# A change to a kernel

A Trainium2 kernel in raw Bass. Each change is traced through the code before it is run; then its result is given, and at the end why.

## The inputs

From the reference program:

~~~python
kernel_name = 'mk_dlrm_tower_d1_rec_r8_9a555a'
~~~

The reference program's inputs, by name, type and shape:

~~~text
r_dense_x: float32 [512, 128]
ids: int32 [512, 26]
tbl_0: float32 [125000, 128]
tbl_1: float32 [1000, 128]
tbl_2: float32 [12500, 128]
tbl_3: float32 [12500, 128]
tbl_4: float32 [1250, 128]
tbl_5: float32 [1000, 128]
tbl_6: float32 [1250, 128]
tbl_7: float32 [12500, 128]
tbl_8: float32 [1000, 128]
tbl_9: float32 [1000, 128]
tbl_10: float32 [1000, 128]
tbl_11: float32 [1250, 128]
tbl_12: float32 [1000, 128]
tbl_13: float32 [1000, 128]
tbl_14: float32 [1000, 128]
tbl_15: float32 [12500, 128]
tbl_16: float32 [1000, 128]
tbl_17: float32 [12500, 128]
tbl_18: float32 [1250, 128]
tbl_19: float32 [1000, 128]
tbl_20: float32 [1250, 128]
tbl_21: float32 [12500, 128]
tbl_22: float32 [12500, 128]
tbl_23: float32 [1250, 128]
tbl_24: float32 [1250, 128]
tbl_25: float32 [1000, 128]
W_top1: float32 [479, 512]
b_top1: float32 [512]
W_top2: float32 [512, 256]
b_top2: float32 [256]
W_top3: float32 [256, 1]
~~~

## The kernel

This version passes the check below.

~~~python
from contextlib import ExitStack
import concourse.bass as bass
from concourse import mybir
P = 128
B = 512
D = 128
NTAB = 26
F = NTAB + 1
DENSE = NTAB
PAIRS = F * (F - 1) // 2
N1, N2 = 512, 256
TILES = B // P
S = 32
SLOTS = P // S
BANK = 512
HALF = S // 2
C1, C2 = N1 // P, N2 // P
LOOKUP = [1, 5, 8, 9, 10, 12, 13, 14, 16, 19, 25]
NL = len(LOOKUP)
FULL = 9
LATER_T = 1
VOC = 1000
VC = 8
VK = VOC // VC
VM = VK // 16 * 16
VD = 3
ACHUNKS = [2] * NL
ABEFORE = [sum(ACHUNKS[:_k]) for _k in range(NL + 1)]
AWAY = 2
RAW = 3
WARM = 12
ROWB = 3
RUN = 4
GATHER = [f for f in range(NTAB) if f not in LOOKUP] + LOOKUP[FULL:]
NGA = len(GATHER)
ORDER = GATHER + LOOKUP[:FULL] + [DENSE]
SLOT_OF = {f: n for n, f in enumerate(ORDER)}
GROUPS = [[4, 4, 4, 3, 2], [4, 4, 4, 3], [4, 4, 4, 3], [4, 4, 4, 2, 1]]
GROUP_AT = [(_t, _g, sum(GROUPS[_t][:_g]), _m) for _t in range(TILES) for _g, _m in enumerate(GROUPS[_t])]
FIRST = [sum(len(_g) for _g in GROUPS[:_t]) for _t in range(TILES + 1)]
GROUPS_AFTER = {1: [0], 2: [1], 3: [2], 4: [3, 4], 6: [5], 7: [6], 8: [7]}
def first_tile(k):
    return 0 if k < FULL else LATER_T
FI = F - 1
GSIZE = [3, 3, 3, 3, 3, 3, 4, 4]
GFROM = [sum(GSIZE[:_g]) for _g in range(len(GSIZE))]
GPITCH = [_a + _m for _a, _m in zip(GFROM, GSIZE)]
GAT = [sum(_m * _p for _m, _p in zip(GSIZE[:_g], GPITCH)) for _g in range(len(GSIZE) + 1)]
ZC = 3
ZK = GAT[-1] // ZC
assert ZK * ZC == GAT[-1] and ZK <= P and sum(GSIZE) == FI
AHALF = 5
JHALF = GFROM[AHALF]
def pair_rows():
    row = {(a, b): a * (2 * F - a - 1) // 2 + b - a - 1 for a in range(F) for b in range(a + 1, F)}
    out = [None] * (ZC * P)
    for g, size in enumerate(GSIZE):
        for m in range(size):
            j = GFROM[g] + m + 1
            for i in range(j):
                c, n = divmod(GAT[g] + m * GPITCH[g] + i, ZK)
                out[c * P + n] = row[tuple(sorted((ORDER[i], ORDER[j])))]
    return out
def build(nc, denseT_in, ids, ids_lookup, tables, W1, W2, b1, b2w3_in, y):
    fp32 = mybir.dt.float32
    fp32r = mybir.dt.float32r
    u32 = mybir.dt.uint32
    i32 = mybir.dt.int32
    i16 = mybir.dt.int16
    ALU = mybir.AluOpType
    ACT = mybir.ActivationFunctionType
    with ExitStack() as ctx:
        def sb(name, shape, dt=fp32):
            return ctx.enter_context(nc.sbuf_tensor(name, shape, dt))
        def ps(name, shape):
            return ctx.enter_context(nc.psum_tensor(name, shape, fp32))
        def sem(name):
            return ctx.enter_context(nc.semaphore(name))
        ids_sb = sb("ids_sb", [P, TILES, NTAB], i32)
        ids_bc = sb("ids_bc", [P, NL, B], i16)
        rows = sb("rows", [P, ROWB, NGA, D])
        ident = sb("ident", [P, P])
        ident_r = sb("ident_r", [P, P], fp32r)
        vnr_i = sb("vnr_i", [P, VC], i32)
        vnr = sb("vnr", [P, VC])
        table_raw = sb("table_raw", [VK, RAW, VC, D])
        table_hi = sb("table_hi", [VK, 2, VC, D], fp32r)
        table_lo = sb("table_lo", [VK, 2, VC, D], fp32r)
        onehot = sb("onehot", [VK, 2, VC, B], fp32r)
        away = sb("away", [VK, 2, AWAY, B])
        featT = sb("featT", [P, TILES, P // RUN, F, RUN])
        denseT = sb("denseT", [P, TILES, P])
        gramT = sb("gramT", [P, FI, S])
        z = sb("z", [P, 2, GAT[-1]])
        zT = sb("zT", [P, ZC, 2, P])
        w1 = sb("w1", [P, ZC + 1, N1])
        w2 = sb("w2", [P, C1, N2])
        b1c = sb("b1c", [P, C1])
        b2w3 = sb("b2w3", [P, 2, N2])
        h1T = sb("h1T", [P, 2, C1, P])
        h2b = sb("h2b", [P, N2])
        h2w = sb("h2w", [P, N2])
        y_sb = sb("y_sb", [P, TILES])
        ps_tp = [ps(f"ps_tp{i}", [P, 4, P]) for i in range(2)]
        ps_gram = ps("ps_gram", [P, 2, BANK])
        ps_z = ps("ps_z", [P, BANK // P, P])
        ps_h1 = [ps(f"ps_h1{i}", [P, TILES, P]) for i in range(2)]
        ps_h2_bank = ps("ps_h2", [P, BANK])
        vnr_ps = ps_h1[1][0:VK, 0, 0:VC]
        last_z = [ps_tp[0][:, 0, :], ps_z[:, 1, :], ps_gram[:, 0, 0:P]]
        ps_h2 = [ps_h2_bank[:, 0:N2]] * (TILES - 1) + [ps_tp[1][:, 0:2, :].rearrange("p a b -> p (a b)")]
        later_bank = [ps_h2_bank, ps_z[:, :, :].rearrange("d c p -> d (c p)")]
        table_bank = [ps_gram[:, k % 2, :] for k in range(FULL)] + later_bank
        ids_in = sem("ids_in")
        bc_in = [sem(f"bc_in_{i}") for i in range(3)]
        dense_in = sem("dense_in")
        dense_used = sem("dense_used")
        w1_in = sem("w1_in")
        w2_in = sem("w2_in")
        small_in = sem("small_in")
        raw_in = [sem(f"raw_in_{i}") for i in range(RAW)]
        ident_zero = sem("ident_zero")
        ident_ready = sem("ident_ready")
        ident_r_ready = sem("ident_r_ready")
        vnr_ready = sem("vnr_ready")
        vnr_copied = sem("vnr_copied")
        rows_in = [[sem(f"rows_in_{t}_{g}") for g in range(len(GROUPS[t]))] for t in range(TILES)]
        hi_done = sem("hi_done")
        lo_done = sem("lo_done")
        onehot_dve = sem("onehot_dve")
        away_done = sem("away_done")
        warm_done = sem("warm_done")
        onehot_act = sem("onehot_act")
        table_done = sem("table_done")
        table_used = sem("table_used")
        group_done = sem("group_done")
        group_used = sem("group_used")
        gram_done = sem("gram_done")
        gramT_done = sem("gramT_done")
        z_done = sem("z_done")
        z_act = sem("z_act")
        ztp_done = sem("ztp_done")
        zT_done = sem("zT_done")
        ztp_last = sem("ztp_last")
        zT_act = sem("zT_act")
        zT_dve = sem("zT_dve")
        h1_done = sem("h1_done")
        h1_relu = sem("h1_relu")
        h2_done = sem("h2_done")
        h2_biased = sem("h2_biased")
        y_ready = sem("y_ready")
        y_out = sem("y_out")
        def square(g):
            return gramT[:, GFROM[g]:GFROM[g] + GSIZE[g], 0:GPITCH[g]]
        def packed(t, g):
            return z[:, t % 2, GAT[g]:GAT[g + 1]].rearrange("p (j i) -> p j i", i=GPITCH[g])
        def bc_ready(k):
            return bc_in[min(k, 2)], 16
        block = ctx.enter_context(nc.Block())
        @block.sync
        def _(sp):
            def load_table(k):
                src = tables[LOOKUP[k]].rearrange("(k c) d -> k c d", c=VC)
                if k >= RAW:
                    sp.wait_ge(hi_done, k - RAW + 1)
                    sp.wait_ge(lo_done, k - RAW + 1)
                sp.dma_start(table_raw[0:VM, k % RAW], src[0:VM]).then_inc(raw_in[k % RAW], 16)
                sp.dma_start(table_raw[VM:VK, k % RAW], src[VM:VK]).then_inc(raw_in[k % RAW], 16)
            def spread_ids(a, b, sem):
                sp.dma_start(ids_bc[:, a:b, :].rearrange("p k b -> p (k b)"),
                             ids_lookup[:, a * B:b * B].broadcast_to([P, (b - a) * B])).then_inc(sem, 16)
            def load_w1(c):
                sp.dma_start(w1[:, c, :], W1[:, c, :]).then_inc(w1_in, 16)
            def load_w2(c):
                sp.dma_start(w2[:, 2 * c:2 * c + 2, :], W2[:, 2 * c:2 * c + 2, :]).then_inc(w2_in, 16)
            sp.dma_start(ids_sb[:, :, :], ids.rearrange("(p t) f -> p t f", t=TILES)).then_inc(ids_in, 16)
            spread_ids(0, 1, bc_in[0])
            load_table(0)
            spread_ids(1, 2, bc_in[1])
            load_table(1)
            spread_ids(2, NL, bc_in[2])
            load_table(2)
            sp.dma_start(denseT[:, :, :], denseT_in.rearrange("d (t p) -> d t p", p=P)).then_inc(dense_in, 16)
            for c in range(ZC + 1):
                load_table(RAW + c)
                load_w1(c)
            for c in range(C1 // 2):
                load_table(RAW + ZC + 1 + c)
                load_w2(c)
            sp.dma_start(b1c[:, :], b1).then_inc(small_in, 16)
            sp.dma_start(b2w3[:, :, :].rearrange("p a n -> p (a n)"), b2w3_in.broadcast_to([P, 2 * N2])).then_inc(small_in, 16)
            for k in range(RAW + ZC + 1 + C1 // 2, NL):
                load_table(k)
            sp.wait_ge(y_ready, TILES)
            with nc.allow_non_contiguous_dma(reason="four results of a sample row are 16 bytes"):
                sp.dma_start(y.rearrange("(p t) o -> p (t o)", t=TILES), y_sb[:, :]).then_inc(y_out, 16)
            sp.wait_ge(y_out, 16)
        @block.gpsimd
        def _(pool):
            nc.gpsimd.memset(ident[:, :], 0.0).then_inc(ident_zero, 1)
            nc.gpsimd.iota(vnr_i[:, :], pattern=[[1, VC]], base=0, channel_multiplier=VC).then_inc(vnr_ready, 1)
            pool.wait_ge(ident_zero, 1)
            nc.gpsimd.affine_select(out=ident[:, :], in_=ident[:, :], compare_op=ALU.not_equal, fill=1.0,
                                    base=0, pattern=[[-1, P]], channel_multiplier=1).then_inc(ident_ready, 1)
            pool.wait_ge(ids_in, 16)
            for t in range(TILES):
                if t >= ROWB:
                    pool.wait_ge(group_done, FIRST[t - ROWB + 1])
                for g, count in enumerate(GROUPS[t]):
                    at = sum(GROUPS[t][:g])
                    for n in range(at, at + count):
                        f = GATHER[n]
                        nc.gpsimd.indirect_dma_start(
                            out=rows[:, t % ROWB, n, :], out_offset=None, in_=tables[f],
                            in_offset=bass.IndirectOffsetOnAxis(ap=ids_sb[:, t, f:f + 1].bitcast(u32), axis=0),
                        ).then_inc(rows_in[t][g], 16)
        @block.tensor
        def _(pe):
            h2_thirds = ps_h2_bank[:, :].rearrange("p (c n) -> p c n", n=P)
            def keep_busy(count, bank=ps_z):
                for _ in range(count):
                    nc.tensor.matmul(bank[:, 0:ZC, :], ident_r[:, :],
                                     ident_r[:, :].rearrange("k (o p) -> k o p", o=1).broadcast_to([P, ZC, P]),
                                     start=True, stop=True)
            def lookup(k):
                if 2 <= k < FULL:
                    pe.wait_ge(table_used, k - 1)
                elif k == FULL + 1:
                    pe.wait_ge(zT_done, 1)
                at = first_tile(k) * P
                pe.wait_ge(hi_done, k + 1)
                for n in range(2 * VC):
                    part, c = (n // VC, n % VC) if k == 0 else (n % 2, n // 2)
                    if c in (0, VD) and part == 0:
                        pe.wait_ge(onehot_dve, 2 * k + c // VD + 1)
                    if c >= VC - ACHUNKS[k] and part == 0:
                        pe.wait_ge(onehot_act, ABEFORE[k + 1] - VC + c + 1)
                    if n == (VC if k == 0 else 1):
                        pe.wait_ge(lo_done, k + 1)
                    last = nc.tensor.matmul(table_bank[k][:, at:B], (table_hi, table_lo)[part][:, k % 2, c, :],
                                            onehot[:, k % 2, c, at:B], start=n == 0, stop=n == 2 * VC - 1)
                last.then_inc(table_done, 1)
            def transpose_group(n):
                t, g, at, m = GROUP_AT[n]
                if n >= 2:
                    pe.wait_ge(group_used, n - 1)
                pe.wait_ge(rows_in[t][g], 16 * m)
                for k in range(m):
                    last = nc.tensor.transpose(ps_tp[n % 2][:, k, :], rows[:, t % ROWB, at + k, :], ident[:, :])
                last.then_inc(group_done, 1)
            def gram(t, bank):
                if bank == 0:
                    pe.wait_ge(group_used, FIRST[t + 1])
                    pe.wait_ge(table_used, FULL if t < LATER_T else NL)
                    pe.wait_ge(dense_used, 1)
                    if t >= 1:
                        pe.wait_ge(gramT_done, t)
                for k in range(HALF):
                    for s in range(SLOTS):
                        p = s * S + bank * HALF + k
                        last = nc.tensor.matmul(ps_gram[s * S:s * S + FI, bank, k * FI:(k + 1) * FI], featT[:, t, p // RUN, 0:FI, p % RUN],
                                                featT[:, t, p // RUN, 1:F, p % RUN], start=True, stop=True, tile_position=(0, s * S))
                last.then_inc(gram_done, 1)
            def transpose_z(t):
                pe.wait_ge(z_done, t + 1)
                if t == 1:
                    pe.wait_ge(table_used, NL)
                if t >= 1:
                    pe.wait_ge(zT_done, t)
                for c in range(ZC):
                    last = nc.tensor.transpose(ps_z[0:ZK, c, :], z[:, t % 2, c * ZK:(c + 1) * ZK], ident[:, :])
                last.then_inc(ztp_done, 1)
            def transpose_last_z(c):
                t = TILES - 1
                if c == 0:
                    pe.wait_ge(z_act, AHALF)
                else:
                    pe.wait_ge(z_done, t + c)
                if c == 1:
                    pe.wait_ge(zT_done, t)
                nc.tensor.transpose(last_z[c][0:ZK], z[:, t % 2, c * ZK:(c + 1) * ZK], ident[:, :]).then_inc(ztp_last, 1)
            def layer1_dense(t, half):
                if t == 0:
                    pe.wait_ge(w1_in, 16 * (ZC + 1))
                    if half == 1:
                        pe.wait_ge(table_done, NL)
                else:
                    pe.wait_ge(h1_relu, C1 * (t - 1) + C1 // 2 * (half + 1))
                for n in range(C1 // 2):
                    m = slice((half * C1 // 2 + n) * P, (half * C1 // 2 + n + 1) * P)
                    nc.tensor.matmul(ps_h1[half][:, n, :], w1[:, ZC, m], denseT[:, t, :], start=n == 0, stop=False)
            def layer1_pairs(t, half, c):
                for n in range(C1 // 2):
                    m = slice((half * C1 // 2 + n) * P, (half * C1 // 2 + n + 1) * P)
                    last = nc.tensor.matmul(ps_h1[half][:, n, :], w1[0:ZK, c, m], zT[0:ZK, c, t % 2, :],
                                            start=False, stop=n == C1 // 2 - 1 and c == ZC - 1)
                if c == ZC - 1:
                    last.then_inc(h1_done, 1)
            def dense(t):
                layer1_dense(t, 0)
                layer1_dense(t, 1)
            def pairs(t, half):
                pe.wait_ge(zT_done, t + 1)
                for c in range(ZC):
                    layer1_pairs(t, half, c)
            def layer2(t):
                if t == 0:
                    pe.wait_ge(w2_in, 16 * C1 // 2)
                    pe.wait_ge(table_used, FULL + 1)
                elif t < TILES - 1:
                    pe.wait_ge(y_ready, t)
                else:
                    pe.wait_ge(group_used, FIRST[TILES])
                    nc.tensor.matmul(ps_h2[t], ident[:, :], b2w3[:, 0, :], start=True, stop=False)
                for c in range(C1):
                    pe.wait_ge(h1_relu, C1 * t + c + 1)
                    last = nc.tensor.matmul(ps_h2[t], h1T[:, t % 2, c, :], w2[:, c, :],
                                            start=c == 0 and t < TILES - 1, stop=c == C1 - 1)
                last.then_inc(h2_done, 1)
            pe.wait_ge(ident_r_ready, 1)
            keep_busy(WARM)
            pe.wait_ge(ident_ready, 1)
            for k in range(FULL):
                lookup(k)
                for n in GROUPS_AFTER.get(k, []):
                    transpose_group(n)
            gram(0, 0)
            lookup(FULL)
            transpose_group(FIRST[2] - 1)
            gram(0, 1)
            layer1_dense(0, 0)
            transpose_group(FIRST[2])
            transpose_z(0)
            pairs(0, 0)
            transpose_group(FIRST[2] + 1)
            lookup(FULL + 1)
            layer1_dense(0, 1)
            pairs(0, 1)
            gram(1, 0)
            layer2(0)
            transpose_group(FIRST[2] + 2)
            dense(1)
            gram(1, 1)
            transpose_group(FIRST[2] + 3)
            transpose_z(1)
            transpose_group(FIRST[3])
            pairs(1, 0)
            pairs(1, 1)
            gram(2, 0)
            layer2(1)
            transpose_group(FIRST[3] + 1)
            gram(2, 1)
            dense(2)
            transpose_z(2)
            transpose_group(FIRST[3] + 2)
            pairs(2, 0)
            pairs(2, 1)
            transpose_group(FIRST[3] + 3)
            layer2(2)
            dense(3)
            pe.wait_ge(y_ready, TILES - 1)
            keep_busy(4, h2_thirds)
            transpose_group(FIRST[3] + 4)
            t = TILES - 1
            gram(t, 0)
            gram(t, 1)
            keep_busy(6, h2_thirds)
            for c in range(ZC):
                transpose_last_z(c)
                if c == 1:
                    pe.wait_ge(zT_act, 1)
                    layer1_pairs(t, 0, 0)
                    layer1_pairs(t, 1, 0)
            for c in range(1, ZC):
                pe.wait_ge(zT_dve, c)
                for half in range(2):
                    layer1_pairs(t, half, c)
            layer2(t)
        @block.scalar
        def _(act):
            def split_hi(k):
                act.wait_ge(raw_in[k % RAW], 32 * (k // RAW + 1))
                if k >= 2:
                    act.wait_ge(table_done, k - 1)
                nc.scalar.copy(table_hi[:, k % 2], table_raw[:, k % RAW]).then_inc(hi_done, 1)
            def write_away(k):
                act.wait_ge(*bc_ready(k))
                if k >= 2:
                    act.wait_ge(onehot_act, ABEFORE[k - 1])
                at = first_tile(k) * P
                for a in range(ACHUNKS[k]):
                    c = VC - ACHUNKS[k] + a
                    nc.scalar.activation(away[:, k % 2, a, at:B], ids_bc[0:VK, k, at:B], ACT.Abs,
                                         scale=-1.0, bias=vnr[0:VK, c:c + 1]).then_inc(away_done, 1)
            def write_onehot(k):
                if k >= 2:
                    act.wait_ge(table_done, k - 1)
                at = first_tile(k) * P
                for a in range(ACHUNKS[k]):
                    act.wait_ge(away_done, ABEFORE[k] + a + 1)
                    nc.scalar.activation(onehot[:, k % 2, VC - ACHUNKS[k] + a, at:B], away[:, k % 2, a, at:B], ACT.Relu,
                                         scale=-1.0, bias=1.0).then_inc(onehot_act, 1)
            def copy_table(k):
                t = first_tile(k)
                act.wait_ge(table_done, k + 1)
                nc.scalar.copy(featT[:, t:TILES, :, SLOT_OF[LOOKUP[k]], :].rearrange("d t p r -> d (t p) r"),
                               table_bank[k][:, t * P:B].rearrange("d (p r) -> d p r", r=RUN)).then_inc(table_used, 1)
            def copy_dense():
                act.wait_ge(dense_in, 16)
                nc.scalar.copy(featT[:, :, :, SLOT_OF[DENSE], :].rearrange("d t p r -> d (t p) r"),
                               denseT[:, :, :].rearrange("d t (p r) -> d (t p) r", r=RUN)).then_inc(dense_used, 1)
            def copy_group(n):
                t, g, at, m = GROUP_AT[n]
                act.wait_ge(group_done, n + 1)
                nc.scalar.copy(featT[:, t, :, at:at + m, :].rearrange("d p f r -> d f p r"),
                               ps_tp[n % 2][:, 0:m, :].rearrange("d f (p r) -> d f p r", r=RUN)).then_inc(group_used, 1)
            def relu1(t, half):
                if t == 0:
                    act.wait_ge(small_in, 32)
                act.wait_ge(h1_done, 2 * t + half + 1)
                for n in range(half * C1 // 2, (half + 1) * C1 // 2):
                    nc.scalar.activation(h1T[:, t % 2, n, :], ps_h1[n // 2][:, n % 2, :], ACT.Relu,
                                         bias=b1c[:, n:n + 1]).then_inc(h1_relu, 1)
            act.wait_ge(vnr_copied, 1)
            nc.scalar.activation(away[:, 0, 0, 0:VC], vnr[0:VK, :], ACT.Abs).then_inc(warm_done, 1)
            act.wait_ge(warm_done, 1)
            write_away(0)
            split_hi(0)
            write_onehot(0)
            write_away(1)
            split_hi(1)
            for k in range(1, FULL):
                write_onehot(k)
                if k == 2:
                    copy_dense()
                write_away(k + 1)
                split_hi(k + 1)
                copy_table(k - 1)
                for n in GROUPS_AFTER.get(k - 1, []):
                    copy_group(n)
            write_onehot(FULL)
            copy_table(FULL - 1)
            for n in GROUPS_AFTER[FULL - 1]:
                copy_group(n)
            write_away(FULL + 1)
            split_hi(FULL + 1)
            write_onehot(FULL + 1)
            copy_table(FULL)
            copy_group(FIRST[2] - 1)
            copy_group(FIRST[2])
            relu1(0, 0)
            copy_group(FIRST[2] + 1)
            copy_table(FULL + 1)
            relu1(0, 1)
            copy_group(FIRST[2] + 2)
            copy_group(FIRST[2] + 3)
            copy_group(FIRST[3])
            relu1(1, 0)
            relu1(1, 1)
            copy_group(FIRST[3] + 1)
            copy_group(FIRST[3] + 2)
            relu1(2, 0)
            relu1(2, 1)
            copy_group(FIRST[3] + 3)
            copy_group(FIRST[3] + 4)
            t = TILES - 1
            act.wait_ge(gramT_done, t + 1)
            act.wait_ge(ztp_done, t - 1)
            for g in range(AHALF):
                nc.scalar.copy(packed(t, g), square(g)).then_inc(z_act, 1)
            act.wait_ge(ztp_last, 1)
            act.wait_ge(h1_done, 2 * (t - 1))
            nc.scalar.copy(zT[0:ZK, 0, t % 2, :], last_z[0][0:ZK]).then_inc(zT_act, 1)
            relu1(t, 0)
            relu1(t, 1)
        @block.vector
        def _(dve):
            def split_lo(k):
                dve.wait_ge(hi_done, k + 1)
                if k >= 2:
                    dve.wait_ge(table_done, k - 1)
                nc.vector.tensor_tensor(table_lo[:, k % 2], table_raw[:, k % RAW], table_hi[:, k % 2].bitcast(fp32),
                                        ALU.subtract).then_inc(lo_done, 1)
            def write_onehot(k, c):
                dve.wait_ge(*bc_ready(k))
                if k >= 2:
                    dve.wait_ge(table_done, k - 1)
                at = first_tile(k) * P
                end = VD if c == 0 else VC - ACHUNKS[k]
                part = [VK, end - c, B - at]
                nc.vector.tensor_tensor(
                    onehot[:, k % 2, c:end, at:B],
                    ids_bc[0:VK, k, at:B].rearrange("k (o b) -> k o b", o=1).broadcast_to(part),
                    vnr_ps[:, c:end].rearrange("k (c o) -> k c o", o=1).broadcast_to(part),
                    ALU.is_equal).then_inc(onehot_dve, 1)
            def table(k):
                write_onehot(k, 0)
                split_lo(k)
                write_onehot(k, VD)
            def transpose_gram(t, low=0, high=FI):
                dve.wait_ge(gram_done, 2 * (t + 1))
                if t >= 1:
                    dve.wait_ge(z_done, t)
                nc.vector.transpose(gramT[:, low:high, :],
                                    ps_gram[:, :, 0:HALF * FI].rearrange("p b (q j) -> p j b q", j=FI)[:, low:high]
                                    ).then_inc(gramT_done, 1)
            def pack_pairs(t, groups=range(len(GSIZE))):
                dve.wait_ge(gramT_done, min(t, TILES - 1) + (2 if t == TILES - 1 else 1))
                if t >= 2:
                    dve.wait_ge(ztp_done, t - 1)
                for g in groups:
                    last = nc.vector.tensor_copy(packed(t, g), square(g))
                last.then_inc(z_done, 1)
            def copy_zT(t):
                dve.wait_ge(ztp_done, t + 1)
                if t >= 2:
                    dve.wait_ge(h1_done, 2 * (t - 1))
                nc.vector.tensor_copy(zT[0:ZK, :, t % 2, :], ps_z[0:ZK, 0:ZC, :]).then_inc(zT_done, 1)
            def copy_last_zT(c):
                t = TILES - 1
                dve.wait_ge(ztp_last, c + 1)
                dve.wait_ge(h1_done, 2 * (t - 1))
                nc.vector.tensor_copy(zT[0:ZK, c, t % 2, :], last_z[c][0:ZK]).then_inc(zT_dve, 1)
            def finish(t):
                dve.wait_ge(h2_done, t + 1)
                if t == 0:
                    dve.wait_ge(small_in, 32)
                src = ps_h2[t]
                if t < TILES - 1:
                    if t >= 1:
                        dve.wait_ge(y_ready, t)
                    nc.vector.tensor_tensor(h2b[:, :], ps_h2[t], b2w3[:, 0, :], ALU.add).then_inc(h2_biased, 1)
                    dve.wait_ge(h2_biased, t + 1)
                    src = h2b[:, :]
                nc.vector.scalar_tensor_tensor(h2w[:, :], src, 0.0, b2w3[:, 1, :], op0=ALU.max, op1=ALU.mult,
                                               accum_out=y_sb[:, t:t + 1]).then_inc(y_ready, 1)
            dve.wait_ge(vnr_ready, 1)
            nc.vector.tensor_copy(vnr[:, :], vnr_i[:, :]).then_inc(vnr_copied, 1)
            nc.vector.tensor_copy(vnr_ps, vnr_i[0:VK, :]).then_inc(vnr_copied, 1)
            dve.wait_ge(ident_ready, 1)
            nc.vector.tensor_copy(ident_r[:, :], ident[:, :]).then_inc(ident_r_ready, 1)
            dve.wait_ge(vnr_copied, 2)
            write_onehot(0, 0)
            write_onehot(0, VD)
            split_lo(0)
            for k in range(1, FULL + 1):
                table(k)
            transpose_gram(0)
            pack_pairs(0)
            copy_zT(0)
            table(FULL + 1)
            finish(0)
            transpose_gram(1)
            pack_pairs(1)
            copy_zT(1)
            finish(1)
            transpose_gram(2)
            pack_pairs(2)
            copy_zT(2)
            finish(2)
            transpose_gram(TILES - 1, 0, JHALF)
            transpose_gram(TILES - 1, JHALF, FI)
            pack_pairs(TILES - 1, range(AHALF, AHALF + 2))
            pack_pairs(TILES - 1, range(AHALF + 2, len(GSIZE)))
            copy_last_zT(1)
            copy_last_zT(2)
            finish(TILES - 1)
_INS = ["denseT", "ids", "ids_lookup"] + [f"tbl_{i}" for i in range(NTAB)] + ["W1", "W2", "b1", "b2w3"]
def kernel(**inputs):
    import numpy as _np
    import concourse.bacc as _bacc
    from concourse import mybir as _mybir
    from concourse.bass_utils import run_bass_kernel_spmd as _run
    a = {name: _np.ascontiguousarray(value) for name, value in inputs.items()}
    a["denseT"] = a["r_dense_x"].reshape(P, TILES, D).transpose(2, 1, 0).reshape(D, B)
    by_feature = a["ids"].reshape(P, TILES, NTAB).transpose(2, 1, 0)[_np.array(LOOKUP)]
    a["ids_lookup"] = _np.ascontiguousarray(by_feature).view(_np.int16).reshape(1, NL * B, 2)[:, :, 0]
    rows = pair_rows()
    w1 = _np.zeros(((ZC + 1) * P, N1), _np.float32)
    kept = _np.array([n for n, r in enumerate(rows) if r is not None])
    w1[kept] = a["W_top1"][_np.array([r for r in rows if r is not None])]
    w1[ZC * P:] = a["W_top1"][PAIRS:]
    a["W1"] = w1.reshape(ZC + 1, P, N1).transpose(1, 0, 2)
    a["W2"] = a["W_top2"].reshape(C1, P, N2).transpose(1, 0, 2)
    a["b1"] = a["b_top1"].reshape(C1, P).T
    a["b2w3"] = _np.concatenate([a["b_top2"], a["W_top3"][:, 0]]).reshape(1, 2 * N2)
    nc = _bacc.Bacc("TRN2", target_bir_lowering=False, num_devices=1)
    arrays, aps = {}, []
    for name in _INS:
        x = _np.ascontiguousarray(a[name])
        arrays[f"in_{name}"] = x
        aps.append(nc.dram_tensor(f"in_{name}", x.shape, _mybir.dt.from_np(x.dtype), kind="ExternalInput").ap())
    y = nc.dram_tensor("out_y", (B, 1), _mybir.dt.float32, kind="ExternalOutput").ap()
    build(nc, aps[0], aps[1], aps[2], aps[3:3 + NTAB], *aps[3 + NTAB:], y)
    r = _run(nc, [arrays], core_ids=[0])
    return r.results[0]["out_y"]
~~~

## The check

Each version is built for the chip and then run in the instruction-level simulator with its race detector on. The run must end, and the outputs must be finite and agree with the reference within bounds. A version can fail by a data race, a semaphore race, a deadlock, NaN or inf, wrong values, a read of memory that it has not written, or a refusal by the build. The simulator fills memory that was never written with NaN and refuses most reads of bytes that still belong to an earlier tile.

## Change 1, to the kernel above

~~~diff
--- before.py
+++ after.py
@@ -38,7 +38,7 @@
 GROUPS = [[4, 4, 4, 3, 2], [4, 4, 4, 3], [4, 4, 4, 3], [4, 4, 4, 2, 1]]
 GROUP_AT = [(_t, _g, sum(GROUPS[_t][:_g]), _m) for _t in range(TILES) for _g, _m in enumerate(GROUPS[_t])]
 FIRST = [sum(len(_g) for _g in GROUPS[:_t]) for _t in range(TILES + 1)]
-GROUPS_AFTER = {1: [0], 2: [1], 3: [2], 4: [3, 4], 6: [5], 7: [6], 8: [7]}
+GROUPS_AFTER = {2: [0], 3: [1], 4: [2], 5: [3, 4], 6: [5], 7: [6], 8: [7]}
 def first_tile(k):
     return 0 if k < FULL else LATER_T
 FI = F - 1
@@ -83,6 +83,7 @@
         ident_r = sb("ident_r", [P, P], fp32r)
         vnr_i = sb("vnr_i", [P, VC], i32)
         vnr = sb("vnr", [P, VC])
+        ids_r = sb("ids_r", [P, TILES], fp32r)
         table_raw = sb("table_raw", [VK, RAW, VC, D])
         table_hi = sb("table_hi", [VK, 2, VC, D], fp32r)
         table_lo = sb("table_lo", [VK, 2, VC, D], fp32r)
@@ -109,10 +110,13 @@
         vnr_ps = ps_h1[1][0:VK, 0, 0:VC]
         last_z = [ps_tp[0][:, 0, :], ps_z[:, 1, :], ps_gram[:, 0, 0:P]]
         ps_h2 = [ps_h2_bank[:, 0:N2]] * (TILES - 1) + [ps_tp[1][:, 0:2, :].rearrange("p a b -> p (a b)")]
-        later_bank = [ps_h2_bank, ps_z[:, :, :].rearrange("d c p -> d (c p)")]
+        first_bank = [ps_h1[0][:, :, :].rearrange("d t p -> d (t p)"), ps_h2_bank]
+        later_bank = [ps_h2_bank, ps_h1[0][:, :, :].rearrange("d t p -> d (t p)")]
         table_bank = [ps_gram[:, k % 2, :] for k in range(FULL)] + later_bank
         ids_in = sem("ids_in")
-        bc_in = [sem(f"bc_in_{i}") for i in range(3)]
+        bc_in = [sem(f"bc_in_{k}") for k in range(1, NL)]
+        ids_r_ready = sem("ids_r_ready")
+        first_ids = sem("first_ids")
         dense_in = sem("dense_in")
         dense_used = sem("dense_used")
         w1_in = sem("w1_in")
@@ -154,8 +158,11 @@
             return gramT[:, GFROM[g]:GFROM[g] + GSIZE[g], 0:GPITCH[g]]
         def packed(t, g):
             return z[:, t % 2, GAT[g]:GAT[g + 1]].rearrange("p (j i) -> p j i", i=GPITCH[g])
-        def bc_ready(k):
-            return bc_in[min(k, 2)], 16
+        def ids_ready(k, reader):
+            return (first_ids, reader + 1) if k == 0 else (bc_in[k - 1], 16)
+        def ids_of(k, reader):
+            at = first_tile(k) * P
+            return first_bank[reader][0:VK, :] if k == 0 else ids_bc[0:VK, k, at:B]
         block = ctx.enter_context(nc.Block())
         @block.sync
         def _(sp):
@@ -166,31 +173,33 @@
                     sp.wait_ge(lo_done, k - RAW + 1)
                 sp.dma_start(table_raw[0:VM, k % RAW], src[0:VM]).then_inc(raw_in[k % RAW], 16)
                 sp.dma_start(table_raw[VM:VK, k % RAW], src[VM:VK]).then_inc(raw_in[k % RAW], 16)
-            def spread_ids(a, b, sem):
-                sp.dma_start(ids_bc[:, a:b, :].rearrange("p k b -> p (k b)"),
-                             ids_lookup[:, a * B:b * B].broadcast_to([P, (b - a) * B])).then_inc(sem, 16)
+            def spread_ids(k):
+                sp.dma_start(ids_bc[:, k, :], ids_lookup[:, k * B:(k + 1) * B].broadcast_to([P, B])).then_inc(bc_in[k - 1], 16)
             def load_w1(c):
                 sp.dma_start(w1[:, c, :], W1[:, c, :]).then_inc(w1_in, 16)
             def load_w2(c):
                 sp.dma_start(w2[:, 2 * c:2 * c + 2, :], W2[:, 2 * c:2 * c + 2, :]).then_inc(w2_in, 16)
             sp.dma_start(ids_sb[:, :, :], ids.rearrange("(p t) f -> p t f", t=TILES)).then_inc(ids_in, 16)
-            spread_ids(0, 1, bc_in[0])
             load_table(0)
-            spread_ids(1, 2, bc_in[1])
+            spread_ids(1)
             load_table(1)
-            spread_ids(2, NL, bc_in[2])
+            spread_ids(2)
             load_table(2)
+            spread_ids(3)
+            load_table(3)
+            spread_ids(4)
             sp.dma_start(denseT[:, :, :], denseT_in.rearrange("d (t p) -> d t p", p=P)).then_inc(dense_in, 16)
             for c in range(ZC + 1):
-                load_table(RAW + c)
+                load_table(RAW + 1 + c)
+                spread_ids(RAW + 2 + c)
                 load_w1(c)
             for c in range(C1 // 2):
-                load_table(RAW + ZC + 1 + c)
+                load_table(RAW + ZC + 2 + c)
+                spread_ids(RAW + ZC + 3 + c)
                 load_w2(c)
             sp.dma_start(b1c[:, :], b1).then_inc(small_in, 16)
             sp.dma_start(b2w3[:, :, :].rearrange("p a n -> p (a n)"), b2w3_in.broadcast_to([P, 2 * N2])).then_inc(small_in, 16)
-            for k in range(RAW + ZC + 1 + C1 // 2, NL):
-                load_table(k)
+            load_table(NL - 1)
             sp.wait_ge(y_ready, TILES)
             with nc.allow_non_contiguous_dma(reason="four results of a sample row are 16 bytes"):
                 sp.dma_start(y.rearrange("(p t) o -> p (t o)", t=TILES), y_sb[:, :]).then_inc(y_out, 16)
@@ -222,11 +231,16 @@
                     nc.tensor.matmul(bank[:, 0:ZC, :], ident_r[:, :],
                                      ident_r[:, :].rearrange("k (o p) -> k o p", o=1).broadcast_to([P, ZC, P]),
                                      start=True, stop=True)
+            def broadcast_first_ids():
+                pe.wait_ge(ids_r_ready, 1)
+                for bank in first_bank:
+                    for t in range(TILES):
+                        last = nc.tensor.matmul(bank[:, t * P:(t + 1) * P], ids_r[:, t:t + 1].broadcast_to([P, P]),
+                                                ident_r[:, :], start=True, stop=True)
+                    last.then_inc(first_ids, 1)
             def lookup(k):
                 if 2 <= k < FULL:
                     pe.wait_ge(table_used, k - 1)
-                elif k == FULL + 1:
-                    pe.wait_ge(zT_done, 1)
                 at = first_tile(k) * P
                 pe.wait_ge(hi_done, k + 1)
                 for n in range(2 * VC):
@@ -263,8 +277,6 @@
                 last.then_inc(gram_done, 1)
             def transpose_z(t):
                 pe.wait_ge(z_done, t + 1)
-                if t == 1:
-                    pe.wait_ge(table_used, NL)
                 if t >= 1:
                     pe.wait_ge(zT_done, t)
                 for c in range(ZC):
@@ -282,8 +294,7 @@
             def layer1_dense(t, half):
                 if t == 0:
                     pe.wait_ge(w1_in, 16 * (ZC + 1))
-                    if half == 1:
-                        pe.wait_ge(table_done, NL)
+                    pe.wait_ge(table_used, NL)
                 else:
                     pe.wait_ge(h1_relu, C1 * (t - 1) + C1 // 2 * (half + 1))
                 for n in range(C1 // 2):
@@ -299,14 +310,14 @@
             def dense(t):
                 layer1_dense(t, 0)
                 layer1_dense(t, 1)
-            def pairs(t, half):
+            def pairs(t):
                 pe.wait_ge(zT_done, t + 1)
-                for c in range(ZC):
-                    layer1_pairs(t, half, c)
+                for half in range(2):
+                    for c in range(ZC):
+                        layer1_pairs(t, half, c)
             def layer2(t):
                 if t == 0:
                     pe.wait_ge(w2_in, 16 * C1 // 2)
-                    pe.wait_ge(table_used, FULL + 1)
                 elif t < TILES - 1:
                     pe.wait_ge(y_ready, t)
                 else:
@@ -318,7 +329,9 @@
                                             start=c == 0 and t < TILES - 1, stop=c == C1 - 1)
                 last.then_inc(h2_done, 1)
             pe.wait_ge(ident_r_ready, 1)
-            keep_busy(WARM)
+            keep_busy(WARM // 2)
+            broadcast_first_ids()
+            keep_busy(WARM // 2)
             pe.wait_ge(ident_ready, 1)
             for k in range(FULL):
                 lookup(k)
@@ -328,24 +341,20 @@
             lookup(FULL)
             transpose_group(FIRST[2] - 1)
             gram(0, 1)
-            layer1_dense(0, 0)
-            transpose_group(FIRST[2])
+            lookup(FULL + 1)
             transpose_z(0)
-            pairs(0, 0)
-            transpose_group(FIRST[2] + 1)
-            lookup(FULL + 1)
-            layer1_dense(0, 1)
-            pairs(0, 1)
+            dense(0)
+            pairs(0)
             gram(1, 0)
             layer2(0)
-            transpose_group(FIRST[2] + 2)
+            for n in range(FIRST[2], FIRST[3] - 1):
+                transpose_group(n)
+            gram(1, 1)
             dense(1)
-            gram(1, 1)
-            transpose_group(FIRST[2] + 3)
+            transpose_group(FIRST[3] - 1)
             transpose_z(1)
+            pairs(1)
             transpose_group(FIRST[3])
-            pairs(1, 0)
-            pairs(1, 1)
             gram(2, 0)
             layer2(1)
             transpose_group(FIRST[3] + 1)
@@ -353,18 +362,14 @@
             dense(2)
             transpose_z(2)
             transpose_group(FIRST[3] + 2)
-            pairs(2, 0)
-            pairs(2, 1)
-            transpose_group(FIRST[3] + 3)
-            layer2(2)
-            dense(3)
-            pe.wait_ge(y_ready, TILES - 1)
-            keep_busy(4, h2_thirds)
-            transpose_group(FIRST[3] + 4)
+            pairs(2)
+            for n in range(FIRST[3] + 3, FIRST[4]):
+                transpose_group(n)
             t = TILES - 1
             gram(t, 0)
             gram(t, 1)
-            keep_busy(6, h2_thirds)
+            layer2(t - 1)
+            dense(t)
             for c in range(ZC):
                 transpose_last_z(c)
                 if c == 1:
@@ -384,13 +389,13 @@
                     act.wait_ge(table_done, k - 1)
                 nc.scalar.copy(table_hi[:, k % 2], table_raw[:, k % RAW]).then_inc(hi_done, 1)
             def write_away(k):
-                act.wait_ge(*bc_ready(k))
+                act.wait_ge(*ids_ready(k, 1))
                 if k >= 2:
                     act.wait_ge(onehot_act, ABEFORE[k - 1])
                 at = first_tile(k) * P
                 for a in range(ACHUNKS[k]):
                     c = VC - ACHUNKS[k] + a
-                    nc.scalar.activation(away[:, k % 2, a, at:B], ids_bc[0:VK, k, at:B], ACT.Abs,
+                    nc.scalar.activation(away[:, k % 2, a, at:B], ids_of(k, 1), ACT.Abs,
                                          scale=-1.0, bias=vnr[0:VK, c:c + 1]).then_inc(away_done, 1)
             def write_onehot(k):
                 if k >= 2:
@@ -431,7 +436,7 @@
             split_hi(1)
             for k in range(1, FULL):
                 write_onehot(k)
-                if k == 2:
+                if k == 5:
                     copy_dense()
                 write_away(k + 1)
                 split_hi(k + 1)
@@ -445,18 +450,16 @@
             write_away(FULL + 1)
             split_hi(FULL + 1)
             write_onehot(FULL + 1)
+            copy_group(FIRST[2] - 1)
             copy_table(FULL)
-            copy_group(FIRST[2] - 1)
-            copy_group(FIRST[2])
+            copy_table(FULL + 1)
             relu1(0, 0)
-            copy_group(FIRST[2] + 1)
-            copy_table(FULL + 1)
             relu1(0, 1)
-            copy_group(FIRST[2] + 2)
-            copy_group(FIRST[2] + 3)
-            copy_group(FIRST[3])
+            for n in range(FIRST[2], FIRST[3]):
+                copy_group(n)
             relu1(1, 0)
             relu1(1, 1)
+            copy_group(FIRST[3])
             copy_group(FIRST[3] + 1)
             copy_group(FIRST[3] + 2)
             relu1(2, 0)
@@ -482,16 +485,17 @@
                 nc.vector.tensor_tensor(table_lo[:, k % 2], table_raw[:, k % RAW], table_hi[:, k % 2].bitcast(fp32),
                                         ALU.subtract).then_inc(lo_done, 1)
             def write_onehot(k, c):
-                dve.wait_ge(*bc_ready(k))
+                dve.wait_ge(*ids_ready(k, 0))
                 if k >= 2:
                     dve.wait_ge(table_done, k - 1)
                 at = first_tile(k) * P
                 end = VD if c == 0 else VC - ACHUNKS[k]
                 part = [VK, end - c, B - at]
+                row = vnr[0:VK, c:end] if k == 0 else vnr_ps[:, c:end]
                 nc.vector.tensor_tensor(
                     onehot[:, k % 2, c:end, at:B],
-                    ids_bc[0:VK, k, at:B].rearrange("k (o b) -> k o b", o=1).broadcast_to(part),
-                    vnr_ps[:, c:end].rearrange("k (c o) -> k c o", o=1).broadcast_to(part),
+                    ids_of(k, 0).rearrange("k (o b) -> k o b", o=1).broadcast_to(part),
+                    row.rearrange("k (c o) -> k c o", o=1).broadcast_to(part),
                     ALU.is_equal).then_inc(onehot_dve, 1)
             def table(k):
                 write_onehot(k, 0)
@@ -539,16 +543,17 @@
             nc.vector.tensor_copy(vnr_ps, vnr_i[0:VK, :]).then_inc(vnr_copied, 1)
             dve.wait_ge(ident_ready, 1)
             nc.vector.tensor_copy(ident_r[:, :], ident[:, :]).then_inc(ident_r_ready, 1)
+            dve.wait_ge(ids_in, 16)
+            nc.vector.tensor_copy(ids_r[:, :], ids_sb[:, :, LOOKUP[0]]).then_inc(ids_r_ready, 1)
             dve.wait_ge(vnr_copied, 2)
             write_onehot(0, 0)
             write_onehot(0, VD)
             split_lo(0)
-            for k in range(1, FULL + 1):
+            for k in range(1, NL):
                 table(k)
             transpose_gram(0)
             pack_pairs(0)
             copy_zT(0)
-            table(FULL + 1)
             finish(0)
             transpose_gram(1)
             pack_pairs(1)
~~~

### Trace

1. The hunks, in order.
- `GROUPS_AFTER`: groups 0-4 move to after lookups 2, 3, 4, 5, 5.
- New SBUF tensor `ids_r` [128, 4] fp32r.
- `first_bank` = `ps_h1[0]`, `ps_h2_bank`; `later_bank[1]` moves from `ps_z` to `ps_h1[0]`; `bc_in` becomes ten semaphores; `ids_r_ready` and `first_ids` are new.
- `ids_ready` and `ids_of` replace `bc_ready`.
- SP: one `spread_ids(k)` per table, new load order.
- PE: `broadcast_first_ids`; `lookup(FULL+1)` loses its `zT_done` wait; `transpose_z(1)` and `layer2(0)` lose `table_used` waits; `layer1_dense(0, *)` gains `table_used, NL`; `pairs(t)` does both halves; schedule reordered, late `keep_busy` calls and `y_ready` wait removed.
- ACT: ids through `ids_of(k, 1)`, `copy_dense` at k == 5, copies and relus reordered.
- DVE: k = 0 reads PSUM ids and SBUF `vnr`; `ids_r` copy added; `table(10)` before `transpose_gram(0)`.

2. Does the broadcast place the right numbers? With `ids_r[:, t:t+1].broadcast_to([P, P])` stationary and `ident_r` moving, `lhsT.T @ rhs` gives out[m, n] = ids_r[n, t]. Column t*128+n thus holds sample n of tile t, feature 1. The host's `transpose(2, 1, 0)` gives t*128+p for the others, so the layouts agree. Ids stay below 1000, ten bits, and each sum has one nonzero product with 1.0. A three-term narrow type would matter only for larger ids. Exactness depends on fp32r holding ten bits; the Trainium skill does not give its width, but the table split into `table_hi` and `table_lo` uses it as a reduced fp32, with bf16's eight bits not in play. Each start=True clears bits, not data, so the earlier 128 columns survive.

3. Who writes `ids_r`? DVE waits `ids_in, 16`, copies from `ids_sb[:, :, LOOKUP[0]]` ([128, 4]), increments `ids_r_ready`; PE waits for it. The copy converts int32 to fp32r, and the output dtype is what the matmul reads. Both matmul operands are fp32r in SBUF, output 128 columns in one bank. A zero step in the stationary operand is an ordinary element step.

4. Readers of `first_bank`. DVE waits `first_ids` >= 1, reached after the four matmuls into `ps_h1[0]`; ACT waits >= 2, after `ps_h2_bank`. Matmuls complete in program order. While DVE reads `ps_h1[0]`, PE writes `ps_h2_bank`, then `ps_z` and, in `lookup(0)`, `ps_gram`; no bank is shared. DVE and ACT read different banks too. In DVE's k = 0 operation only the ids come from PSUM, since `row` is `vnr[0:VK, c:end]`, covered by `vnr_copied, 2`. For k >= 1, `ids_bc` is SBUF and `vnr_ps` PSUM. One PSUM tensor input each time.

5. Could `lookup(9)` overwrite `ps_h2_bank` under ACT? `lookup(0)` waited `onehot_act` up to 2, and each of those instructions waited `away_done`, so both Abs reads were over. Could `lookup(10)` overwrite `ps_h1[0]` under DVE? `lookup(0)` waited `onehot_dve` 2. Both close.

6. With `zT_done` gone from `lookup(10)`, what protects its bank? It now writes `ps_h1[0]`, not `ps_z`. The next writer is `layer1_dense(0, 0)`, behind `pe.wait_ge(table_used, NL)` = 11, after ACT's copy. `ps_h1[1]` holds `vnr_ps`, last read by `write_onehot(10, VD)`; `lookup(10)` waits `onehot_dve` 22, and `table_used` 11 follows. `layer2(0)` writes `ps_h2_bank` after the same wait. Stale bits in columns 128-511 of `ps_h1[0]` are cleared by `start=n == 0`.

7. SP by hand. Tables: 0, 1, 2, 3, then 4..7, then 8, 9, then 10. Spreads: 1, 2, 3, 4, then 5..8, then 9, 10, each to `bc_in[k-1]`, indices 0..9. `load_table(3)` waits `hi_done` and `lo_done` 1, which need only table 0 and the PE broadcast. `spread_ids(5)` sits behind `load_table(4)`, needing both at 2. `spread_ids(10)` sits behind `load_table(9)`, needing 7, while `write_away(10)` follows `split_hi(9)`. No cycle. `ids_bc[:, 0, :]` is unwritten and unread.

8. Group transposes. `FIRST` = 0, 5, 9, 13, 18. After lookup 5 PE does groups 3 and 4; group 4 needs `group_used` 3, given by `copy_group(2)` in ACT's iteration k = 5, after `copy_table(4)`. ACT's writes and splits before it need at most `table_done` 5. Group 5 needs `group_used` 4 from iteration 6, whose `split_hi(7)` needs `table_done` 6. Group 8 needs 7, given in iteration 8. Pool's wait for 5 is met after lookup 5, and tile 0's rows are then read.

9. `lookup(10)` now precedes `transpose_z(0)`: ACT's `write_away(10)`, `split_hi(10)`, `write_onehot(10)` need `table_done` 9 and DVE's `table(10)` precedes `transpose_gram(0)`, so PE advances. ACT's `copy_group(8)` before `copy_table(9)` needs group 8, issued before `lookup(10)`. `dense(0)` then has `table_used` 11 and `w1_in` 64.

10. Middle trips. `pairs(0)` raises `h1_done` to 2; both relus run before copies 9..12. PE `gram(1,0)` needs `group_used` 9, already given. Groups 9, 10, 11 need 8, 9, 10; `dense(1)` needs relu 2 and 4; group 12 needs 11. DVE's `finish(0)` needs `h2_done` 1, issued before `gram(1,1)`. `pairs(1)` precedes group 13, as ACT's relus precede `copy_group(13)`. `gram(2,0)` needs 13; group 15 needs 14; `pairs(2)` follows it, matching ACT's copies 14 and 15 ahead of `relu1(2,*)`.

11. Tail. Groups 16 and 17 need 15 and 16. `gram(3,0)` needs 18, with copies 16 and 17 after `relu1(2,1)`, whose `h1_done` 6 came from `pairs(2)`. `layer2(2)` waits `y_ready` 2 and relu 12. DVE's `finish(2)` waits `h2_done` 3, then transposes gram 3; PE's last transposes need those and nothing reverses the order.

12. What did the removed `y_ready, TILES - 1` guard? The `keep_busy` writes to `ps_h2_bank`, also removed; `layer2(3)` writes `ps_tp[1]`, guarded by `group_used` 18. Its read of `b2w3` needs the small load: `layer2(2)` waited `y_ready` 2, and `finish(0)` waited `small_in, 32`.

13. Reused buffers. `relu1(2)` overwrites `h1T` slot 0 after `h1_done` 5, later in PE order than `layer2(0)`; `relu1(3)` overwrites slot 1 after `layer2(1)`. `copy_zT(2)` waits `h1_done` 2, which still means both halves of tile 0. `transpose_z(1)` keeps `zT_done, t`. Last transposes land in `ps_tp[0]` (18 used), `ps_z` (`zT_done` 3) and `ps_gram` bank 0 (`z_done` 5 after `gramT_done` 5).

14. The extra SBUF is 16 bytes of data, and about 72 semaphores are below the 256 on the core, of which some are reserved. No fault was found. The riskiest new access is `lookup(10)` and then layer 1 in `ps_h1[0]`; `pe.wait_ge(table_used, NL)` closes it. What remains is the builder's acceptance of the broadcast fp32r stationary operand. The forecast is a pass.

Verdict before the run: it passes the check (chance of passing: 88 in 100).

### Result

The version passed the check.

## Why change 1 passed

A near version failed with a data race:

~~~text
PsumBankConflict: PSUM bank conflict (core 0): Activation READ(ps_h10) and the earlier DVE READ(ps_h10) both use PSUM bank 5, partitions 0-31, and nothing orders them: the earlier instruction is DVE instruction #6 and engine Activation is only synchronized with DVE instructions through #4.
Prior Instruction I-1580 : DVE TensorTensor wait:S[first_ids]>=1 out=[dt.float32r@onehot_set+1536:[[8192, 125], [1, 1536]]] in=[dt.float32@ps_h10_set:[[512, 125], [0, 3], [1, 512]], dt.float32@vnr_set+3:[[8, 125], [1, 3], [0, 512]]] op=AluOpType.is_equal  update:S[onehot_dve]++1
[cut]
~~~

From that version to this one:

~~~diff
--- before.py
+++ after.py
@@ -111,4 +111,5 @@
         last_z = [ps_tp[0][:, 0, :], ps_z[:, 1, :], ps_gram[:, 0, 0:P]]
         ps_h2 = [ps_h2_bank[:, 0:N2]] * (TILES - 1) + [ps_tp[1][:, 0:2, :].rearrange("p a b -> p (a b)")]
+        first_bank = [ps_h1[0][:, :, :].rearrange("d t p -> d (t p)"), ps_h2_bank]
         later_bank = [ps_h2_bank, ps_h1[0][:, :, :].rearrange("d t p -> d (t p)")]
         table_bank = [ps_gram[:, k % 2, :] for k in range(FULL)] + later_bank
@@ -158,9 +159,9 @@
         def packed(t, g):
             return z[:, t % 2, GAT[g]:GAT[g + 1]].rearrange("p (j i) -> p j i", i=GPITCH[g])
-        def ids_ready(k):
-            return (first_ids, 1) if k == 0 else (bc_in[k - 1], 16)
-        def ids_of(k):
+        def ids_ready(k, reader):
+            return (first_ids, reader + 1) if k == 0 else (bc_in[k - 1], 16)
+        def ids_of(k, reader):
             at = first_tile(k) * P
-            return ps_h1[0][0:VK, :, :].rearrange("k t p -> k (t p)") if k == 0 else ids_bc[0:VK, k, at:B]
+            return first_bank[reader][0:VK, :] if k == 0 else ids_bc[0:VK, k, at:B]
         block = ctx.enter_context(nc.Block())
         @block.sync
@@ -233,8 +234,9 @@
             def broadcast_first_ids():
                 pe.wait_ge(ids_r_ready, 1)
-                for t in range(TILES):
-                    last = nc.tensor.matmul(ps_h1[0][:, t, :], ids_r[:, t:t + 1].broadcast_to([P, P]), ident_r[:, :],
-                                            start=True, stop=True)
-                last.then_inc(first_ids, 1)
+                for bank in first_bank:
+                    for t in range(TILES):
+                        last = nc.tensor.matmul(bank[:, t * P:(t + 1) * P], ids_r[:, t:t + 1].broadcast_to([P, P]),
+                                                ident_r[:, :], start=True, stop=True)
+                    last.then_inc(first_ids, 1)
             def lookup(k):
                 if 2 <= k < FULL:
@@ -388,5 +390,5 @@
                 nc.scalar.copy(table_hi[:, k % 2], table_raw[:, k % RAW]).then_inc(hi_done, 1)
             def write_away(k):
-                act.wait_ge(*ids_ready(k))
+                act.wait_ge(*ids_ready(k, 1))
                 if k >= 2:
                     act.wait_ge(onehot_act, ABEFORE[k - 1])
@@ -394,5 +396,5 @@
                 for a in range(ACHUNKS[k]):
                     c = VC - ACHUNKS[k] + a
-                    nc.scalar.activation(away[:, k % 2, a, at:B], ids_of(k), ACT.Abs,
+                    nc.scalar.activation(away[:, k % 2, a, at:B], ids_of(k, 1), ACT.Abs,
                                          scale=-1.0, bias=vnr[0:VK, c:c + 1]).then_inc(away_done, 1)
             def write_onehot(k):
@@ -484,5 +486,5 @@
                                         ALU.subtract).then_inc(lo_done, 1)
             def write_onehot(k, c):
-                dve.wait_ge(*ids_ready(k))
+                dve.wait_ge(*ids_ready(k, 0))
                 if k >= 2:
                     dve.wait_ge(table_done, k - 1)
@@ -493,5 +495,5 @@
                 nc.vector.tensor_tensor(
                     onehot[:, k % 2, c:end, at:B],
-                    ids_of(k).rearrange("k (o b) -> k o b", o=1).broadcast_to(part),
+                    ids_of(k, 0).rearrange("k (o b) -> k o b", o=1).broadcast_to(part),
                     row.rearrange("k (c o) -> k c o", o=1).broadcast_to(part),
                     ALU.is_equal).then_inc(onehot_dve, 1)
~~~

The easiest place to break was table 0's ids. They now sit in PSUM, and two engines read them at about the same time. The PSUM page of the Trainium skill says ScalarE and VectorE on one bank and quadrant collide, reads against reads included.

The near version had one copy in `ps_h1[0]` and one `first_ids` increment. Its message names bank 5, partitions 0-31. The earlier access is DVE #6, the `is_equal` writing `onehot_set+1536`, which is chunk 3 and so `write_onehot(0, VD)`. Activation was synchronized only through #4, which counting the DVE code makes the `ids_r` copy, reached through PE. The Activation reader is likely `write_away(0)`; that part of the message is cut.

This version broadcasts into both entries of `first_bank`. `return first_bank[reader][0:VK, :] if k == 0` gives DVE `ps_h1[0]` and ACT `ps_h2_bank`. `(first_ids, reader + 1)` makes ACT wait until the second bank is filled.

Later writers are ordered too. `lookup(0)` waits for both DVE and both ACT onehot increments before PE reaches `lookup(9)` in `ps_h2_bank` or `lookup(10)` in `ps_h1[0]`. Layer 1 and layer 2 then sit behind `pe.wait_ge(table_used, NL)`, which is 11.

The trace in hindsight. The forecast was right. Step 4 decided it: "DVE and ACT read different banks too" is exactly what the near version lacked, and steps 5 and 6 order the later writers.

Step 1 is false in "one `spread_ids(k)` per table": the calls cover tables 1 to 10, ten for eleven tables, as step 7 lists them. Step 14's "about 72 semaphores" recounts to 69, still below the 256 on the core, of which some are reserved.

Steps 2 and 3 rested partly on a guess about fp32r width and the broadcast stationary operand. The pass settles both for the build and the simulator only; on a chip, not run.

To carry over. When a change moves data from SBUF to PSUM, list each engine that reads it and check that two engines either use different banks (or quadrants) or are ordered by a semaphore, even when both only read.
